# A change to a kernel

A Trainium2 kernel in Tile for eight cores. Each change is traced through the code before it is run; then its result is given, and at the end why.

## The inputs

From the reference program:

~~~python
kernel_name = 'mk_perceiver_d1_seqx_r4_191c13'
~~~

The reference program's inputs, by name, type and shape, before any split over the cores:

~~~text
x: bfloat16 [128, 32, 1024]
ctx_1024: bfloat16 [128, 257, 256]
mask_SxS2_ff0: bfloat16 [32, 257]
L0_attn_Lambda_ri: bfloat16 [64, 2]
L0_attn_p_ri: bfloat16 [64, 2]
L0_attn_q_ri: bfloat16 [64, 2]
L0_attn_Vc_ri: bfloat16 [64, 64, 2]
L0_attn_Ct_ri: bfloat16 [1, 64, 2]
L0_attn_Bp: bfloat16 [64, 1]
L0_attn_D: bfloat16 [1]
L0_attn_log_step: bfloat16 [1]
L0_ffn_A_w: bfloat16 [512, 1024]
L0_ffn_B_w: bfloat16 [1024, 512]
L0_ffn_Wq_w: bfloat16 [16, 1024]
L0_ffn_keys: bfloat16 [64, 16]
~~~

## The kernel

This version passes the check below.

~~~python
import numpy as np
import ml_dtypes
import concourse.bass as bass
import concourse.tile as tile
from concourse import mybir
from concourse.kernels.custom_comms.operand import DstId, get_peer_info, remote_transfer
from concourse.libnrt import PhysicalAddress
A = mybir.AluOpType
F = mybir.ActivationFunctionType
AX = mybir.AxisListType
f32 = mybir.dt.float32
bf16 = mybir.dt.bfloat16
PSUM = bass.MemoryType.PSUM
NB = 16
NT = 4
EPS = 1e-5
def input_shard_spec():
    c = ("core_a", "core_b", "hbm")
    return {"x": (c, None, None), "ctx_1024": (c, None, None)}
def _consts():
    p = np.arange(128)
    ident = np.eye(128)
    onehot = (np.arange(256)[None, :] % 32 == p[:, None] % 32).astype(float)
    col = np.arange(32)
    indk = np.zeros((128, 4, 2, 32))
    for bi in range(4):
        for h in range(2):
            indk[:, bi, h, :] = col[None, :] == (bi * 8 + h * 4 + p[:, None] // 32)
    cb = np.concatenate([ident, onehot, indk.reshape(128, 256), np.kron(np.eye(4), np.eye(32)[::-1])], axis=1)
    k = np.arange(1024)
    phi = np.pi * k / 1024
    cos2 = np.cos(phi).reshape(2, 512)
    sin2 = np.sin(phi).reshape(2, 512)
    cosn = np.repeat(cos2, 64, axis=0)
    sinn = np.repeat(sin2, 64, axis=0)
    kk = 128 * np.arange(8)[None, :] + p[:, None]
    cosc = np.cos(np.pi * kk / 1024)
    ph = 2 * np.pi * kk[:, None, :] * (np.arange(8)[None, :, None] + 0.5) / 1024
    er, ei = np.cos(ph), np.sin(ph)
    e = np.zeros((128, 2, 8, 2, 8))
    e[:, 0, :, 0, :] = er
    e[:, 0, :, 1, :] = -ei
    e[:, 1, :, 0, :] = ei
    e[:, 1, :, 1, :] = er
    ang = 2 * np.pi * np.outer(p, p) / 128
    dc = np.cos(ang) / 1024
    ds = -np.sin(ang) / 1024
    tri = (p[:, None] < p[None, :]).astype(float)
    cf = np.concatenate([cosn, sinn, cosc, e.reshape(128, 256), dc, ds, tri], axis=1)
    return cb.astype(ml_dtypes.bfloat16), cf.astype(np.float32)
def kernel(tc, ins, outs):
    nc = tc.nc
    V, S, T, G = nc.vector, nc.scalar, nc.tensor, nc.gpsimd
    x, ctx, mask = ins["x"], ins["ctx_1024"], ins["mask_SxS2_ff0"]
    out = outs[0]
    cb_np, cf_np = _consts()
    cb_d = nc.inline_tensor(cb_np, name="const_b")
    cf_d = nc.inline_tensor(cf_np, name="const_f")
    from contextlib import ExitStack
    with ExitStack() as es:
        sb1 = es.enter_context(tc.tile_pool(name="sb1", bufs=1))
        sb2 = es.enter_context(tc.tile_pool(name="sb2", bufs=2))
        sb3 = es.enter_context(tc.tile_pool(name="sb3", bufs=3))
        psc = es.enter_context(tc.tile_pool(name="psc", bufs=2, space=PSUM))
        pmm = es.enter_context(tc.tile_pool(name="pmm", bufs=1, space=PSUM))
        pff = es.enter_context(tc.tile_pool(name="pff", bufs=1, space=PSUM))
        p1 = es.enter_context(tc.tile_pool(name="p1", bufs=1, space=PSUM))
        dr = es.enter_context(tc.tile_pool(name="dr", bufs=1, space=bass.MemoryType.DRAM))
        every = sb1.tile([128, 7, NT, 1024], bf16, name="every")
        xf = x[:, :, :].flatten_outer_dims()
        xt = [sb1.tile([128, 1024], bf16, name=f"x{t}") for t in range(NT)]
        cn = []
        def load_ctx(t, parts, extra=None):
            c = sb1.tile([128, 4, 2, 256], bf16, name=f"ctx{t}", tag="cx", bufs=3)
            cn.append(c)
            n = 4 // parts
            for i in range(parts):
                nc.sync.dma_start(
                    out=c[:, i * n:(i + 1) * n].rearrange("p b c f -> p b (c f)"),
                    in_=ctx[t * 4 + i * n:t * 4 + (i + 1) * n, 0:256, :].rearrange("b (p c) f -> p b (c f)", c=2))
                if extra is not None and i == 0:
                    nc.sync.dma_start(out=extra[:], in_=mask[:, :].unsqueeze(0).broadcast_to([4, 32, 257]))
        prm_b = sb1.tile([64, 6], bf16, name="prm_b")
        lam_b = sb1.tile([64, 2], bf16, name="lam_b")
        vc_b = sb1.tile([64, 64, 2], bf16, name="vc_b")
        bp_b = sb1.tile([64, 64], bf16, name="bp_b")
        ls_b = sb1.tile([64, 1], bf16, name="ls_b")
        d_b = sb1.tile([1, 1], bf16, name="d_b")
        cb = sb1.tile([128, 768], bf16, name="cb")
        cf = sb1.tile([128, 1672], f32, name="cf")
        warm = sb1.tile([1, 1], f32, name="warm")
        V.memset(warm[:], 0.0)
        v256 = sb1.tile([32, NT, 33], bf16, name="v256")
        V.memset(v256[:], 1.0)
        ctl = sb1.tile([NB, 256], bf16, name="ctl")
        nc.scalar.dma_start(out=xt[0][:, 512:1024], in_=xf[0:128, 512:1024])
        S.activation(warm[:], warm[:], F.Exp)
        nhalf = sb1.tile([128, 1], f32, name="nhalf")
        V.memset(nhalf[:], -0.5)
        mrep = sb1.tile([128, 257], bf16, name="mrep")
        nc.sync.dma_start(out=xt[0][:, 0:512], in_=xf[0:128, 0:512])
        nc.sync.dma_start(out=cb[:], in_=cb_d[:, :])
        load_ctx(0, 4, mrep)
        nc.scalar.dma_start(out=vc_b[:], in_=ins["L0_attn_Vc_ri"][:, :, :])
        nc.scalar.dma_start(out=bp_b[:], in_=ins["L0_attn_Bp"][:, :].rearrange("n o -> o n").broadcast_to([64, 64]))
        nc.scalar.dma_start(out=prm_b[:, 0:2], in_=ins["L0_attn_Ct_ri"][0, :, :])
        nc.scalar.dma_start(out=cf[:, 0:1024], in_=cf_d[:, 0:1024])
        nc.gpsimd.dma_start(out=prm_b[:, 2:4], in_=ins["L0_attn_q_ri"][:, :])
        nc.gpsimd.dma_start(out=prm_b[:, 4:6], in_=ins["L0_attn_p_ri"][:, :])
        nc.gpsimd.dma_start(out=lam_b[:], in_=ins["L0_attn_Lambda_ri"][:, :])
        nc.gpsimd.dma_start(out=ls_b[:], in_=ins["L0_attn_log_step"][:].unsqueeze(0).broadcast_to([64, 1]))
        nc.gpsimd.dma_start(out=ctl[:], in_=ctx[:, 256, :])
        def load_v256(eng, t):
            eng.dma_start(
                out=v256[:, t, 0:32],
                in_=ctx[t * 4:t * 4 + 4, 256, :].rearrange("b (g d) -> b g d", d=32))
        load_v256(nc.gpsimd, 0)
        ident = cb[:, 0:128]
        onehot = cb[:, 128:384]
        flip = cb[:, 640:768]
        indk = cb[:, 384:640].rearrange("p (b h c) -> p b h c", b=4, h=2)
        a_n = sb1.tile([128, 4, 1024], bf16, name="a_n")
        b_n = sb1.tile([128, 8, 512], bf16, name="b_n")
        wq = sb1.tile([16, 1024], bf16, name="wq")
        ky = sb1.tile([64, 16], bf16, name="ky")
        nc.sync.dma_start(out=xt[1][:], in_=xf[128:256, :])
        load_ctx(1, 1)
        nc.sync.dma_start(out=cf[:, 1024:1672], in_=cf_d[:, 1024:1672])
        nc.sync.dma_start(out=d_b[:], in_=ins["L0_attn_D"][:].unsqueeze(0))
        for t in range(1, NT):
            load_v256(nc.sync, t)
        nc.sync.dma_start(out=a_n[:], in_=ins["L0_ffn_A_w"][:, :].rearrange("(j p) m -> p j m", p=128))
        nc.sync.dma_start(out=wq[:], in_=ins["L0_ffn_Wq_w"][:, :])
        nc.sync.dma_start(out=ky[:], in_=ins["L0_ffn_keys"][:, :])
        nc.sync.dma_start(out=b_n[:], in_=ins["L0_ffn_B_w"][:, :].rearrange("(j p) m -> p j m", p=128))
        for t in range(2, NT):
            nc.sync.dma_start(out=xt[t][:], in_=xf[t * 128:(t + 1) * 128, :])
            load_ctx(t, 1)
        v33 = [sb1.tile([128, 4, 2, 8, 33], bf16, name=f"v33_{t}") for t in range(2)]
        for t in range(2):
            V.memset(v33[t][:, :, :, :, 32:33], 1.0)
        ones = sb1.tile([128, 1], bf16, name="ones")
        V.memset(ones[:], 1.0)
        mz = sb1.tile([128, 32], bf16, name="mz")
        V.memset(mz[:], 0.0)
        mrows = [sb1.tile([128, 128], bf16, name=f"mrow{i}") for i in range(2)]
        for m in mrows:
            V.memset(m[:], 0.0)
        crow = sb1.tile([128, 1024], bf16, name="crow")
        V.memset(crow[:], 0.0)
        k256 = sb1.tile([128, 2, NB], bf16, name="k256")
        def tail_keys():
            V.tensor_copy(mz[0:32, :], mrep[0:32, 256:257].broadcast_to([32, 32]))
            ptl = p1.tile([128, 2, NB], bf16, name="ptl", tag="tr")
            for h in range(2):
                T.transpose(ptl[:, h], ctl[:, h * 128:(h + 1) * 128], ident[0:NB, 0:NB])
            V.tensor_copy(k256[:], ptl[:])
        kd = sb1.tile([128, NT, 4, 2, 32], bf16, name="kd")
        vd = sb1.tile([32, 2, 4, 8, 33], bf16, name="vd")
        def tails_k(t):
            for h in range(2):
                (V if t == 0 else G).tensor_tensor(
                    kd[:, t, :, h, :], indk[:, :, h, :],
                    k256[:, h, t * 4:t * 4 + 4].unsqueeze(2).broadcast_to([128, 4, 32]), A.mult)
        def tails_v(t):
            G.tensor_tensor(
                vd[:, t % 2].rearrange("p b g e -> p (b g) e"),
                ident[0:32, 0:32].unsqueeze(2).broadcast_to([32, 32, 33]),
                v256[:, t, :].unsqueeze(1).broadcast_to([32, 32, 33]), A.mult)
        def rstd_of(mv, name, scale=1.0):
            ve = sb3.tile([128, 2], f32, name=name, tag="rstd")
            if scale == 1.0:
                V.tensor_scalar(ve[:, 0:1], mv[:, 1:2], EPS, None, A.add)
            else:
                V.tensor_scalar(ve[:, 0:1], mv[:, 1:2], EPS, scale, A.add, A.mult)
            G.tensor_tensor(ve[:, 1:2], ve[:, 0:1], nhalf[:], A.pow)
            return ve[:, 1:2]
        def stats(src, name):
            st = sb3.tile([128, 2, 6], f32, name=name + "s", tag="bst")
            for i in range(2):
                V.bn_stats(st[:, i], src[:, i * 512:(i + 1) * 512])
            mv = sb3.tile([128, 2], f32, name=name + "m", tag="bmv")
            V.bn_aggr(mv[:], st[:])
            return mv
        rcs = sb1.tile([128, 16, 8], f32, name="rcs")
        xp, qT, et, kT, ex, an, x1T = {}, {}, {}, {}, {}, {}, {}
        qs = {}
        def q_stats(t):
            mv = stats(xt[t], f"q{t}")
            rs = rstd_of(mv, f"qr{t}", 32.0)
            xp[t] = sb2.tile([128, 2, 4, 4, 32], bf16, name="xp", bufs=3)
            for h in range(2):
                (V if t == 0 else G).tensor_copy(xp[t][:, h], xt[t][:, h * 512:(h + 1) * 512].rearrange("p (g r d) -> p r g d", g=4, r=4))
            qs[t] = (mv, rs)
        def q_norm(t):
            mv, rs = qs[t]
            qn = sb2.tile([128, 1024], bf16, name="qn", bufs=1)
            V.tensor_scalar(qn[:], xp[t][:].rearrange("p h r g d -> p (h r g d)"), mv[:, 0:1], rs, A.subtract, A.mult)
            qs[t] = qn
        def q_trans(t):
            pq = p1.tile([128, 2, 4, 128], bf16, name="pq", tag="tr")
            qv = qs[t][:].rearrange("p (h r k) -> p h r k", h=2, r=4)
            for h in range(2):
                for r in range(4):
                    T.transpose(pq[:, h, r], qv[:, h, r], ident)
            qT[t] = sb2.tile([128, 2, 4, 128], bf16, name="qT")
            V.tensor_copy(qT[t][:, 0], pq[:, 0])
            S.copy(qT[t][:, 1], pq[:, 1])
        def q_tail(t, safe=False):
            pe = p1.tile([32, 128], f32, name="pe", tag="tr")
            T.matmul(pe[:], lhsT=mz[:], rhs=onehot[:, 0:128], start=True, stop=False)
            for bi in range(4):
                for h in range(2):
                    T.matmul(pe[:].rearrange("p (r s) -> p r s", r=4), lhsT=kd[:, t, bi, h, :],
                             rhs=qT[t][:, h, :, bi * 32:bi * 32 + 32], start=False, stop=(bi == 3 and h == 1 and not safe))
            if safe:
                for bi in range(4):
                    T.matmul(pe[:], lhsT=place[:, 24 - 8 * bi:56 - 8 * bi], rhs=nmT[4 * t + bi][0:8, :], start=False,
                             stop=(bi == 3))
            et[t] = sb2.tile([32, 128], bf16, name="et")
            S.activation(et[t][:], pe[:], F.Exp)
        def keys(i):
            t, bi = divmod(i, 4)
            pk = p1.tile([128, 2, 256], bf16, name="pk", tag="tr")
            for h in range(2):
                for c in range(2):
                    T.transpose(pk[:, h, c * 128:(c + 1) * 128], cn[t][:, bi, c, h * 128:(h + 1) * 128], ident)
            kT[i] = sb2.tile([128, 2, 256], bf16, name="kT", bufs=3)
            (S.copy if i in (2, 4) else V.tensor_copy)(kT[i][:], pk[:])
        def vals(i):
            t, bi = divmod(i, 4)
            G.tensor_copy(v33[t % 2][:, bi, :, :, 0:32], cn[t][:, bi].rearrange("p c (g d) -> p c g d", d=32))
        pss = {}
        def scores(i, safe=False):
            t, bi = divmod(i, 4)
            ps = [psc.tile([128, 2, 2, 2, 128], f32, name="ps") for _ in range(2)]
            for c in range(2):
                for g in range(4):
                    lo = 32 * g
                    T.matmul(ps[g // 2][:, g % 2, :, c, :], lhsT=mrep[lo:lo + 32, c:256:2],
                             rhs=onehot[lo:lo + 32, :].rearrange("p (h k) -> p h k", h=2),
                             start=(c == 0), stop=False, skip_group_check=True)
            for c in range(2):
                for h in range(2):
                    for g in range(4):
                        lo = 32 * g
                        T.matmul(ps[g // 2][:, g % 2, h, c, :].rearrange("p (r s) -> p r s", r=4),
                                 lhsT=kT[i][lo:lo + 32, h, c * 128:(c + 1) * 128],
                                 rhs=qT[t][lo:lo + 32, h, :, bi * 32:bi * 32 + 32],
                                 start=False, stop=(c == 1 and h == 1 and not safe), skip_group_check=True)
            if safe:
                for c in range(2):
                    for h in range(2):
                        for g in range(4):
                            T.matmul(ps[g // 2][:, g % 2, h, c, :], lhsT=select[:, 4 * h + g, :], rhs=nmT[i][:],
                                     start=False, stop=(c == 1 and h == 1), skip_group_check=True)
            pss[i] = ps
        def expo(i, gp):
            e = sb3.tile([128, 2, 2, 2, 128], bf16, name="e", bufs=4)
            S.activation(e[:], pss[i][gp][:], F.Exp)
            ex[i, gp] = e
        nmT = {}
        place = select = None
        def max_setup():
            nonlocal place, select
            place = sb1.tile([8, 56], bf16, name="place")
            V.memset(place[:], 0.0)
            V.tensor_copy(place[:, 24:32], ident[0:8, 0:8])
            select = sb1.tile([128, 8, 128], bf16, name="select", tag="s4a")
            V.tensor_copy(select[:], ident[:, 0:8].unsqueeze(2).broadcast_to([128, 8, 128]))
        def maxes(i):
            t, bi = divmod(i, 4)
            qb = sb1.tile([128, 2, 4, 32], bf16, name="qb", tag="s4b")
            V.tensor_copy(qb[:], qT[t][:, :, :, bi * 32:bi * 32 + 32])
            m8 = sb1.tile([128, 8], f32, name="m8", tag="s4c")
            for h in range(2):
                for g in range(4):
                    lo = 32 * g
                    pm = p1.tile([128, 257], f32, name="pmax", tag="pv")
                    for c in range(2):
                        T.matmul(pm[:, c * 128:(c + 1) * 128], lhsT=onehot[lo:lo + 32, 0:128],
                                 rhs=mrep[lo:lo + 32, c:256:2], start=(c == 0), stop=False, skip_group_check=True)
                    T.matmul(pm[:, 256:257], lhsT=onehot[lo:lo + 32, 0:128], rhs=mrep[lo:lo + 32, 256:257],
                             start=False, stop=False, skip_group_check=True)
                    lq = qb[lo:lo + 32, h].rearrange("p r s -> p (r s)")
                    T.matmul(pm[:, 0:256], lhsT=lq, rhs=kT[i][lo:lo + 32, h, :], start=False, stop=False,
                             skip_group_check=True)
                    T.matmul(pm[:, 256:257], lhsT=lq, rhs=k256[lo:lo + 32, h, i:i + 1], start=False, stop=True,
                             skip_group_check=True)
                    V.tensor_reduce(m8[:, 4 * h + g:4 * h + g + 1], pm[:], AX.X, A.max)
            mb = sb1.tile([128, 8], bf16, name="m8b", tag="s4d")
            V.tensor_scalar(mb[:], m8[:], -1.0, None, A.mult)
            pt = p1.tile([8, 128], bf16, name="pmt", tag="tr")
            T.transpose(pt[:], mb[:], ident)
            nmT[i] = sb1.tile([128, 128], bf16, name=f"nmT{bi}", tag=f"nmT{bi}")
            V.memset(nmT[i][:], 0.0)
            V.tensor_copy(nmT[i][0:8, :], pt[:])
        pvs = {}
        def values(i, gp):
            t, bi = divmod(i, 4)
            if gp == 0:
                pv = pvs[i] = p1.tile([128, 8, 33], f32, name="pv", tag="pv")
                T.matmul(pv[:], lhsT=et[t][:], rhs=vd[:, t % 2, bi], start=True, stop=False, skip_group_check=True)
            pv = pvs[i]
            for g2 in range(2):
                for h in range(2):
                    g = h * 4 + gp * 2 + g2
                    for c in range(2):
                        T.matmul(pv[:, g, :], lhsT=ex[i, gp][:, g2, h, c, :], rhs=v33[t % 2][:, bi, c, g, :],
                                 start=False, stop=(gp == 1 and g2 == 1 and h == 1 and c == 1),
                                 skip_group_check=True)
            if gp == 0:
                return
            rc = rcs[:, i]
            V.reciprocal(rc, pv[:, :, 32])
            an[i] = sb1.tile([128, 8, 32], bf16, name=f"an{bi}", tag=f"an{bi}", bufs=2)
            V.tensor_tensor(an[i][:], pv[:, :, 0:32], rc.unsqueeze(2).broadcast_to([128, 8, 32]), A.mult)
        toep = sb1.tile([128, 1024], bf16, name="toep")
        def s4_gen():
            cosn, sinn = cf[:, 0:512], cf[:, 512:1024]
            cosc = cf[:, 1024:1032]
            ec = cf[:, 1032:1288].rearrange("p (o i) -> p o i", o=16)
            dc, ds = cf[:, 1288:1416], cf[:, 1416:1544]
            tri = cf[:, 1544:1672]
            eye2 = sb1.tile([64, 128], f32, name="eye2")
            G.tensor_copy(eye2[:].rearrange("p (c j) -> p c j", c=2),
                          ident[0:64, 0:64].unsqueeze(1).broadcast_to([64, 2, 64]))
            w = sb1.tile([64, 128], f32, name="s4w")
            G.tensor_tensor(w[:].rearrange("p (c j) -> p c j", c=2),
                            vc_b[:].rearrange("p j c -> p c j"),
                            bp_b[:].unsqueeze(1).broadcast_to([64, 2, 64]), A.mult)
            X = sb1.tile([64, 2, 2], f32, name="s4X")
            Y = sb1.tile([64, 2, 2], f32, name="s4Y")
            V.tensor_reduce(Y[:, 0, :], w[:].rearrange("p (c j) -> p c j", c=2), AX.X, A.add)
            G.tensor_copy(X[:], prm_b[:, 0:4].rearrange("p (a c) -> p a c", a=2))
            G.tensor_copy(Y[:, 1, :], prm_b[:, 4:6])
            prm = sb1.tile([64, 20], f32, name="prm")
            t1 = sb1.tile([64, 2, 2, 2], f32, name="s4t1")
            t2 = sb1.tile([64, 2, 2, 2], f32, name="s4t2")
            for i, tt in ((0, t1), (1, t2)):
                G.tensor_tensor(tt[:].rearrange("p a b c -> p a (b c)"),
                                X[:, :, i:i + 1].broadcast_to([64, 2, 4]),
                                Y[:].rearrange("p b c -> p (b c)").unsqueeze(1).broadcast_to([64, 2, 4]), A.mult)
            vm = prm[:, 0:16].rearrange("p (m a b c) -> p m a b c", m=2, a=2, b=2)
            G.tensor_tensor(vm[:, 0, :, :, 0], t1[:, :, :, 0], t2[:, :, :, 1], A.add)
            G.tensor_tensor(vm[:, 0, :, :, 1], t1[:, :, :, 1], t2[:, :, :, 0], A.subtract)
            G.tensor_copy(vm[:, 1, :, :, 0], vm[:, 0, :, :, 1])
            G.tensor_scalar(vm[:, 1, :, :, 1], vm[:, 0, :, :, 0], -1.0, None, A.mult)
            G.tensor_scalar(prm[:, 16:17], lam_b[:, 0:1], -1.0, None, A.mult)
            G.tensor_copy(prm[:, 17:18], lam_b[:, 1:2])
            ex = sb1.tile([64, 1], f32, name="s4ex")
            S.activation(ex[:], ls_b[:], F.Exp, scale=-1.0)
            G.tensor_scalar(prm[:, 18:19], ex[:], 2.0, None, A.mult)
            yield
            pp = pmm.tile([128, 19], f32, name="pp", tag="mm")
            T.matmul(pp[:], lhsT=eye2[:], rhs=prm[:, 0:19], start=True, stop=True)
            pm = sb1.tile([128, 19], f32, name="pm")
            V.tensor_copy(pm[:], pp[:])
            a = sb1.tile([128, 512], f32, name="s4a")
            b = sb1.tile([128, 512], f32, name="s4b")
            c = sb1.tile([128, 512], f32, name="s4c")
            d = sb1.tile([128, 512], f32, name="s4d")
            S.activation(a[:], cosn, F.Copy, scale=pm[:, 16:17])
            S.activation(c[:], cosn, F.Copy, scale=pm[:, 17:18])
            V.scalar_tensor_tensor(b[:], sinn, pm[:, 18:19], c[:], A.mult, A.subtract)
            yield
            S.activation(c[:], a[:], F.Square)
            S.activation(d[:], b[:], F.Square)
            V.tensor_tensor(d[:], d[:], c[:], A.add)
            yield
            ts = sb1.tile([128, 8, 8], f32, name="s4ts")
            pt = [pmm.tile([128, 4, 8], f32, name="pt0", tag="mm"), pff.tile([128, 4, 8], f32, name="pt1", tag="ff")]
            def recip(q):
                cols = slice(q * 128, (q + 1) * 128)
                V.reciprocal(c[:, cols], d[:, cols])
                G.tensor_tensor(a[:, cols], a[:, cols], c[:, cols], A.mult)
                G.tensor_tensor(b[:, cols], b[:, cols], c[:, cols], A.mult)
            def fold(q):
                for ab, part in ((a, slice(0, 8)), (b, slice(8, 16))):
                    for h in range(2):
                        lo = 64 * h
                        T.matmul(pt[h][:, q, :], lhsT=ab[lo:lo + 64, q * 128:(q + 1) * 128], rhs=pm[lo:lo + 64, part],
                                 start=(q == 0 and ab is a), stop=(q == 3 and ab is b), skip_group_check=True)
            recip(0)
            yield
            recip(1)
            yield
            recip(2)
            fold(0)
            yield
            recip(3)
            fold(1)
            yield
            fold(2)
            yield
            fold(3)
            for h in range(2):
                V.tensor_copy(ts[:, h * 4:h * 4 + 4, :], pt[h][:])
            z = sb1.tile([128, 12, 8], f32, name="s4z")
            ar = sb1.tile([128, 2, 8], f32, name="s4ar")
            def tx(i):
                return ts[:, :, 2 * i:2 * i + 2].rearrange("p o c -> p c o")
            def both(v):
                return v.unsqueeze(1).broadcast_to([128, 2, 8])
            def m(o, p, q, op=A.mult):
                G.tensor_tensor(o, p, q, op)
            m(z[:, 0:2], tx(3), both(cosc))
            G.tensor_scalar(z[:, 0], z[:, 0], 1.0, None, A.add)
            m(z[:, 4:6], tx(1), both(ts[:, :, 4]))
            m(z[:, 6:8], tx(1), both(ts[:, :, 5]))
            m(z[:, 2:4], z[:, 0:2], z[:, 0:2])
            m(z[:, 8], z[:, 4], z[:, 7], A.subtract)
            m(z[:, 9], z[:, 5], z[:, 6], A.add)
            m(z[:, 2], z[:, 2], z[:, 3], A.add)
            m(z[:, 4:6], z[:, 8:10], both(z[:, 0]))
            V.reciprocal(z[:, 3], z[:, 2])
            m(z[:, 6:8], z[:, 8:10], both(z[:, 1]))
            m(z[:, 8], z[:, 4], z[:, 7], A.add)
            m(z[:, 9], z[:, 5], z[:, 6], A.subtract)
            m(z[:, 2], z[:, 3], cosc)
            m(z[:, 8:10], z[:, 8:10], both(z[:, 2]))
            m(ar[:], tx(0), z[:, 8:10], A.subtract)
            pb = sb1.tile([128, 16, 16], f32, name="s4pb")
            G.tensor_tensor(pb[:], ec, ar[:].rearrange("p a b -> p (a b)").unsqueeze(1).broadcast_to([128, 16, 16]),
                            A.mult)
            yield
            bs = sb1.tile([128, 16], f32, name="s4bs")
            V.tensor_reduce(bs[:], pb[:], AX.X, A.add)
            pkk = pmm.tile([128, 8], f32, name="pkk", tag="mm")
            T.matmul(pkk[:], lhsT=dc, rhs=bs[:, 0:8], start=True, stop=False)
            T.matmul(pkk[:], lhsT=ds, rhs=bs[:, 8:16], start=False, stop=True)
            ks = sb1.tile([128, 8], f32, name="ks")
            V.tensor_copy(ks[:], pkk[:])
            V.tensor_tensor(ks[0:1, 0:1], ks[0:1, 0:1], d_b[:], A.add)
            kb = sb1.tile([128, 8], bf16, name="kb")
            V.tensor_copy(kb[:], ks[:])
            kpad = dr.tile([1, 1536], bf16, name="kpad")
            zr = sb1.tile([1, 512], bf16, name="zr")
            G.memset(zr[:], 0.0)
            nc.sync.dma_start(out=kpad[:, 0:512], in_=zr[:])
            nc.sync.dma_start(out=kpad[0, 512:1536].rearrange("(p e) -> p e", e=8), in_=kb[:])
            base = kpad[:]
            hank = sb1.tile([128, 1024], bf16, name="hank", tag="s4d")
            for g in range(4):
                src = bass.AP(base.tensor, base.offset + 512 - 31 - 128 * g, [[1, 32], [1, 1024]])
                nc.sync.dma_start(out=hank[32 * g:32 * g + 32, :], in_=src)
            cs = sb1.tile([128, 4, 8], f32, name="cs")
            G.tensor_copy(cs[:, 0], kb[:])
            for j, st in enumerate((1, 2, 4)):
                G.tensor_copy(cs[:, j + 1, 0:st], cs[:, j, 0:st])
                G.tensor_tensor(cs[:, j + 1, st:8], cs[:, j, st:8], cs[:, j, 0:8 - st], A.add)
            yield
            pc = pmm.tile([128, 1], f32, name="pc", tag="mm")
            T.matmul(pc[:], lhsT=tri, rhs=cs[:, 3, 7:8], start=True, stop=True)
            cr = sb1.tile([128, 1], f32, name="cr")
            V.tensor_copy(cr[:], pc[:])
            crb = sb1.tile([128, 8], bf16, name="crb")
            V.tensor_scalar(crb[:], cs[:, 3], cr[:], None, A.add)
            nc.sync.dma_start(out=crow[0:1, :].rearrange("a (p e) -> a p e", e=8), in_=crb[:])
            for h in range(2):
                ph = pmm.tile([128, 512], f32, name="ph", tag="mm")
                T.matmul(ph[:], lhsT=flip, rhs=hank[:, h * 512:(h + 1) * 512], start=True, stop=True)
                (S.copy if h else V.tensor_copy)(toep[:, h * 512:(h + 1) * 512], ph[:])
        def conv(po, lhs, h, last=True, part=None):
            n = 0 if part != 1 else 1
            for hh in range(h + 1) if part is None else (part,):
                for r in range(4):
                    off = 512 * (h - hh) - 32 * r
                    if off >= 0:
                        o, w = po[:, :], toep[:, off:off + 512]
                    else:
                        o, w = po[:, -off:512], toep[:, 0:512 + off]
                    T.matmul(o, lhsT=lhs(hh, r), rhs=w, start=(n == 0), stop=(last and hh == h and r == 3),
                             skip_group_check=True)
                    n += 1
        aT = sb1.tile([128, 8, 512], bf16, name="aT")
        bT = sb1.tile([128, 4, 1024], bf16, name="bT")
        wT = sb1.tile([128, 8, 64], bf16, name="wT")
        def weights_gen():
            ac = a_n
            am = sb1.tile([128, 8], f32, name="am")
            for j in range(4):
                S.activation(aT[:, 2 * j:2 * j + 2, :].rearrange("p a b -> p (a b)"), a_n[:, j], F.Copy, scale=-1.0 / 1024, accum_out=am[:, j:j + 1])
                yield
                pw = pff.tile([128, 8, 128], bf16, name="pw2", tag="ff")
                for i in range(8):
                    T.transpose(pw[:, i], b_n[:, i, j * 128:(j + 1) * 128], ident)
                V.tensor_scalar(bT[:, j, :], pw[:].rearrange("p j n -> p (j n)"), 2.0, None, A.mult)
                yield
            for j in range(4):
                V.tensor_scalar(ac[:, j], a_n[:, j], am[:, j:j + 1], None, A.add)
            yield
            for m2 in range(4):
                pw = pff.tile([128, 2, 4, 128], bf16, name="pw", tag="ff")
                for i in range(2):
                    for j in range(4):
                        T.transpose(pw[:, i, j], ac[:, j, (m2 * 2 + i) * 128:(m2 * 2 + i + 1) * 128], ident)
                S.copy(aT[:, m2 * 2:m2 * 2 + 2, :], pw[:].rearrange("p i j n -> p i (j n)"))
                yield
            pk = pff.tile([16, 64], bf16, name="pkey", tag="ff")
            T.transpose(pk[:], ky[:], ident[0:64, 0:64])
            kyT = sb1.tile([16, 64], bf16, name="kyT")
            V.tensor_copy(kyT[:], pk[:])
            wc = wq
            S.activation(wT[0:16].rearrange("p m e -> p (m e)"), wq[:, 0:512], F.Copy, scale=-1.0 / 1024, accum_out=am[0:16, 5:6])
            S.activation(wT[0:16].rearrange("p m e -> p (m e)"), wq[:, 512:1024], F.Copy, scale=-1.0 / 1024, accum_out=am[0:16, 6:7])
            V.tensor_tensor(am[0:16, 4:5], am[0:16, 5:6], am[0:16, 6:7], A.add)
            V.tensor_scalar(wc[:], wq[:], am[0:16, 4:5], None, A.add)
            yield
            pw = pff.tile([128, 8, 64], f32, name="pwt", tag="ff")
            for m in range(8):
                T.matmul(pw[:, m], lhsT=wc[:, m * 128:(m + 1) * 128], rhs=kyT[:], start=(m == 0), stop=(m == 7),
                         skip_group_check=True)
            V.tensor_copy(wT[:], pw[:])
        x2s, st2s = {}, {}
        def rest1(t):
            x1 = sb2.tile([128, 2, 4, 128], bf16, name="x1T")
            xv = xp[t][:].rearrange("p h r g d -> p h r (g d)")
            for h in range(2):
                px = pmm.tile([128, 4, 128], f32, name="px", tag="mm")
                for r in range(4):
                    T.matmul(px[:, r, :], lhsT=xv[:, h, r], rhs=ident, start=(r == 0), stop=False,
                             skip_group_check=True)
                for bi in range(4):
                    T.matmul(px[:, :, bi * 32:bi * 32 + 32],
                             lhsT=an[4 * t + bi][:, h * 4:h * 4 + 4, :],
                             rhs=ident.rearrange("p (r s) -> p r s", r=4), start=False, stop=(bi == 3),
                             skip_group_check=True)
                S.copy(x1[:, h], px[:])
                yield
            x1s = sb2.tile([128, 1024], bf16, name="x1s", bufs=2)
            st = sb3.tile([128, 2, 6], f32, name="c_st", tag="bst")
            for h in range(2):
                pi = pmm.tile([128, 512], f32, name="pi", tag="mm")
                pv_ = pi[:].rearrange("p (g r d) -> p r g d", g=4, r=4)
                for r in range(4):
                    T.matmul(pv_[:, r], lhsT=x1[:, h, r, :], rhs=ident.rearrange("p (g d) -> p g d", g=4),
                             start=(r == 0), stop=(r == 3), skip_group_check=True)
                S.copy(x1s[:, h * 512:(h + 1) * 512], pi[:])
                V.bn_stats(st[:, h], x1s[:, h * 512:(h + 1) * 512])
                if h == 0:
                    yield
            mv = sb3.tile([128, 2], f32, name="c_mv", tag="bmv")
            V.bn_aggr(mv[:], st[:])
            mb = sb2.tile([128, 1], bf16, name="mb")
            V.tensor_scalar(mb[:], mv[:, 0:1], -1.0, None, A.mult)
            rs = rstd_of(mv, f"cr{t}")
            yield
            x2 = x2s[t] = sb2.tile([128, 1024], bf16, name="x2", bufs=2)
            st2 = sb3.tile([128, 2, 6], f32, name="f_st", tag="bst2", bufs=2)
            for h in range(2):
                p = pmm.tile([128, 512], f32, name="po", tag="mm")
                conv(p, lambda hh, r: x1[:, hh, r, :], h, last=False, part=0)
                if h == 0:
                    mean_row(t, mb)
                yield
                if h == 1:
                    conv(p, lambda hh, r: x1[:, hh, r, :], h, last=False, part=1)
                T.matmul(p[:], lhsT=mrows[t % 2][:], rhs=crow[:, h * 512:(h + 1) * 512], start=False, stop=True,
                         skip_group_check=True)
                V.scalar_tensor_tensor(x2[:, h * 512:(h + 1) * 512], p[:], rs, x1s[:, h * 512:(h + 1) * 512],
                                       A.mult, A.add)
                V.bn_stats(st2[:, h], x2[:, h * 512:(h + 1) * 512])
                if h == 0:
                    yield
            st2s[t] = st2
        def mean_row(t, mb):
            pm_ = p1.tile([1, 128], f32, name="pmean", tag="tr")
            T.matmul(pm_[:], lhsT=mb[:], rhs=ident, start=True, stop=True)
            V.tensor_copy(mrows[t % 2][0:1, :], pm_[:])
        def rest2(t, send=None, store=None):
            x2 = x2s[t]
            u2T = sb2.tile([128, 8, 128], bf16, name="u2T", bufs=1)
            pu = pff.tile([128, 8, 128], bf16, name="pu", tag="ff")
            for m in range(8):
                T.transpose(pu[:, m], x2[:, m * 128:(m + 1) * 128], ident)
            S.copy(u2T[:, 0:4], pu[:, 0:4])
            V.tensor_copy(u2T[:, 4:8], pu[:, 4:8])
            mv2 = sb3.tile([128, 2], f32, name="f_mv", tag="bmv2", bufs=2)
            V.bn_aggr(mv2[:], st2s[t][:])
            rs2 = rstd_of(mv2, f"fr{t}")
            yield
            psr = pff.tile([128, 64], f32, name="psr", tag="ff")
            for m in range(8):
                T.matmul(psr[:], lhsT=u2T[:, m], rhs=wT[:, m], start=(m == 0), stop=(m == 7))
            s0 = sb2.tile([128, 64], f32, name="s0")
            V.tensor_copy(s0[:], psr[:])
            yield
            r8 = sb2.tile([128, 16], f32, name="r8")
            s1 = sb2.tile([128, 64], f32, name="s1")
            s2 = sb2.tile([128, 64], f32, name="s2")
            nm = sb2.tile([128, 4], f32, name="nm")
            V.max(r8[:, 0:8], s0[:])
            V.scalar_tensor_tensor(nm[:, 0:1], r8[:, 0:1], -1.0, rs2, A.mult, A.mult)
            eg = sb2.tile([128, 64], f32, name="eg")
            S.activation(eg[:], s0[:], F.Exp, bias=nm[:, 0:1], scale=rs2)
            V.match_replace(s1[:], r8[:, 0:8], s0[:], -3e38)
            V.max(r8[:, 8:16], s1[:])
            V.match_replace(s2[:], r8[:, 8:16], s1[:], -3e38)
            gt = sb2.tile([128, 64], f32, name="gt")
            V.scalar_tensor_tensor(gt[:], s2[:], -3e38, eg[:], A.is_le, A.mult, accum_out=nm[:, 1:2])
            V.reciprocal(nm[:, 2:3], nm[:, 1:2])
            V.tensor_tensor(nm[:, 3:4], nm[:, 2:3], rs2, A.mult)
            pz = pff.tile([128, 512], f32, name="pz", tag="ff")
            for m in range(4):
                T.matmul(pz[:], lhsT=u2T[:, m], rhs=aT[:, m], start=(m == 0), stop=False)
            yield
            for m in range(4, 8):
                T.matmul(pz[:], lhsT=u2T[:, m], rhs=aT[:, m], start=False, stop=(m == 7))
            zg = sb2.tile([128, 64, 8], bf16, name="zg")
            V.scalar_tensor_tensor(zg[:], pz[:].rearrange("p (e k) -> p e k", k=8), nm[:, 3:4],
                                   gt[:].unsqueeze(2).broadcast_to([128, 64, 8]), A.mult, A.mult)
            yield
            zf = zg[:].rearrange("p e k -> p (e k)")
            pzt = pff.tile([128, 4, 128], bf16, name="pzt", tag="ff")
            for n in range(4):
                T.transpose(pzt[:, n], zf[:, n * 128:(n + 1) * 128], ident)
            zT = sb2.tile([128, 4, 128], bf16, name="zT")
            V.tensor_copy(zT[:], pzt[:])
            yield
            o = sb2.tile([128, 1024], bf16, name="o")
            for h in range(2):
                pf = pff.tile([128, 512], f32, name="pf", tag="ff")
                for n in range(4):
                    T.matmul(pf[:], lhsT=zT[:, n], rhs=bT[:, n, h * 512:(h + 1) * 512], start=(n == 0), stop=(n == 3))
                V.tensor_tensor(o[:, h * 512:(h + 1) * 512], pf[:], x2[:, h * 512:(h + 1) * 512], A.add)
                if t == NT - 1 and store is not None:
                    send(t, o, h, NT - 1 + h)
                    store()
                yield
            if t < NT - 1 or store is None:
                send(t, o, slice(0, 2), t)
        of = out[:, :, :].flatten_outer_dims().rearrange("(r t p) (h f) -> t p r h f", r=8, p=128, h=2)
        late = []
        total = []
        flags = sb1.tile([128, 8, 1], f32, name="flags")
        redo = nc.dram_tensor("redo", [8, 128, NT * 1024], bf16, kind="Internal")
        phys = {}
        for k in range(128):
            pa = PhysicalAddress.from_phys(k)
            phys[pa.to_logical()] = pa
        with tc.collective(replica_groups=[list(range(8))], shared_outs=[every[:], flags[:], redo[:]], sems=NT + 3) as cc, \
                tc.manual_schedule():
            def send(t, o, h, k):
                cols = slice(0, 1024) if isinstance(h, slice) else slice(h * 512, (h + 1) * 512)
                pat = of[t].rearrange("p r h f -> p r (h f)")[:, :, cols]
                if k == 0:
                    cc.wait_entry_barrier(synchronizes=[every[:]])
                for arm in tc.SwitchCoreId([mybir.EngineType.Pool], n=128):
                    rank = arm.logical % 8
                    base = arm.logical - rank
                    if rank:
                        peer = get_peer_info(arm.pa, phys[base])
                        cc.remote_dma_fused([remote_transfer(
                            dst_ids=[DstId(rid=phys[base].rid, pnc=phys[base].pnc)],
                            dma_engine_mask=peer.peer_dma_mask, remote_sem=cc.sems[k].sem,
                            src=o[:, cols], dst=every[:, rank - 1, t, cols])])
                late.append((k, pat, o[:, cols], every[:, :, t, cols]))
            def store():
                while late:
                    k, pat, own, got = late.pop(0)
                    for arm in tc.SwitchCoreId([mybir.EngineType.Pool, mybir.EngineType.SP], n=128):
                        if arm.logical % 8 == 0:
                            inc = sum(get_peer_info(phys[arm.logical + q], arm.pa).peer_dma_mask.bit_count()
                                      for q in range(1, 8))
                            cc.wait_inc(cc.sems[k], inc, acquire=[got])
                            nc.sync.dma_start(out=pat[:, 0], in_=own)
                            nc.sync.dma_start(out=pat[:, 1:8], in_=got)
            def nxt(it):
                return next(it, None)
            s4 = s4_gen()
            wts = weights_gen()
            q_stats(0)
            q_norm(0)
            keys(0)
            nxt(s4)
            q_trans(0)
            vals(0)
            r1 = r2 = iter(())
            s4_at = {(0, 1), (0, 3), (1, 1), (1, 3), (2, 1), (2, 3), (3, 1), (3, 3), (5, 1), (7, 1)}
            def s4_step(i, p):
                if (i, p) in s4_at:
                    nxt(s4)
            for i in range(27):
                t, bi = divmod(i, 4)
                live = i < 16
                if live:
                    scores(i)
                if i == 0:
                    tail_keys()
                    tails_k(0)
                s4_step(i, 1)
                nxt(r1)
                if live:
                    expo(i, 0)
                if i == 1:
                    q_tail(0)
                    tails_v(0)
                if i + 1 < 16:
                    keys(i + 1)
                    vals(i + 1)
                if 4 <= i < 9:
                    nxt(wts)
                nxt(r2)
                if bi == 3 and t + 1 < NT:
                    q_trans(t + 1)
                if 1 <= i <= 16:
                    values(i - 1, 0)
                s4_step(i, 3)
                if bi == 1:
                    for _ in r1:
                        pass
                    r1 = rest1(t - 1) if 1 <= t <= 4 else iter(())
                nxt(r1)
                if live:
                    expo(i, 1)
                if 1 <= i <= 16:
                    values(i - 1, 1)
                if 4 <= i < 9:
                    nxt(wts)
                s4_step(i, 4)
                if bi == 1:
                    for _ in r2:
                        pass
                    r2 = rest2(t - 2, send, store) if 2 <= t <= 5 else iter(())
                nxt(r2)
                if 4 <= i < 9:
                    nxt(wts)
                if bi == 0 and 0 < t < NT:
                    q_tail(t)
                if bi == (1 if t else 0) and t + 1 < NT:
                    q_stats(t + 1)
                if bi == 2 and t + 1 < NT:
                    q_norm(t + 1)
                if bi == 3 and t + 1 < NT:
                    tails_k(t + 1)
                    tails_v(t + 1)
                if i == 16:
                    c1 = sb1.tile([128, 128], f32, name="c1", tag="s4a")
                    c2 = sb1.tile([128, 128], f32, name="c2", tag="s4b")
                    bad = sb1.tile([128, 2], f32, name="bad")
                    rf = rcs[:].rearrange("p i g -> p (i g)")
                    V.tensor_scalar(c1[:], rf, 1e-15, None, A.is_ge)
                    V.scalar_tensor_tensor(c2[:], rf, 1e15, c1[:], A.is_le, A.mult, accum_out=bad[:, 0:1])
                    V.tensor_scalar(bad[:, 0:1], bad[:, 0:1], -1.0, 128.0, A.mult, A.add)
                    on = sb1.tile([128, 128], f32, name="on", tag="s4c")
                    V.memset(on[:], 1.0)
                if i == 17:
                    pb = p1.tile([128, 1], f32, name="pbad", tag="tr")
                    T.matmul(pb[:], lhsT=on[:], rhs=bad[:, 0:1], start=True, stop=True)
                    V.tensor_copy(bad[:, 1:2], pb[:])
                if i == 18:
                    inc = cc.remote_dma_broadcast_einops(flags[:], bad[:, 1:2], remote_sem=cc.sems[NT + 1],
                                                         repeat="R p f -> S p R f")
                    cc.wait_inc(cc.sems[NT + 1], inc, acquire=[flags[:]])
                if i == 22:
                    fm = sb1.tile([128, 1], f32, name="fm")
                    V.tensor_reduce(fm[:], flags[:].rearrange("p r f -> p (r f)"), AX.X, A.max)
                    fi = sb1.tile([128, 1], mybir.dt.int32, name="fi")
                    V.tensor_copy(fi[:], fm[:])
                if bi == 2:
                    store()
            for _ in r2:
                pass
            store()
            anybad = nc.values_load(fi[0:1, 0:1], min_val=0, max_val=16384)
            with tc.If(anybad > 0):
                max_setup()
                del cn[:]
                for t in range(NT):
                    load_ctx(t, 1)
                    q_stats(t)
                    q_norm(t)
                    q_trans(t)
                    tails_k(t)
                    tails_v(t)
                    for i in range(4 * t, 4 * t + 4):
                        keys(i)
                        maxes(i)
                    q_tail(t, True)
                    for i in range(4 * t, 4 * t + 4):
                        keys(i)
                        vals(i)
                        scores(i, True)
                        for gp in range(2):
                            expo(i, gp)
                        for gp in range(2):
                            values(i, gp)
                    for _ in rest1(t):
                        pass
                    def resend(t, o, h, k):
                        return cc.remote_dma_broadcast_einops(
                            redo[:, :, t * 1024:(t + 1) * 1024], o[:], remote_sem=cc.sems[NT + 2],
                            repeat="R p f -> S R p f")
                    o_t = []
                    for _ in rest2(t, lambda *a: o_t.append(a)):
                        pass
                    total.append(resend(*o_t[0]))
                cc.wait_inc(cc.sems[NT + 2], sum(total), acquire=[redo[:, :, :]])
                for t in range(NT):
                    nc.sync.dma_start(out=of[t].rearrange("p r h f -> p r (h f)"),
                                      in_=redo[:, :, t * 1024:(t + 1) * 1024].rearrange("r p f -> p r f"))
~~~

## The check

Each version is built for the chip and then run in the instruction-level simulator with its race detector on. The run must end, and the outputs must be finite and agree with the reference within bounds. A version can fail by a data race, a semaphore race, a deadlock, NaN or inf, wrong values, a read of memory that it has not written, or a refusal by the build. The simulator fills memory that was never written with NaN and refuses most reads of bytes that still belong to an earlier tile. Tile gives a tile its slot at its first write; tiles of one tag take their slots in the order in which the code first writes them, while other ready work may be reordered; a deadlock over slots is found when the kernel is built.

## Change 1, to the kernel above

~~~diff
--- before.py
+++ after.py
@@ -204,8 +204,7 @@
                 for r in range(4):
                     T.transpose(pq[:, h, r], qv[:, h, r], ident)
             qT[t] = sb2.tile([128, 2, 4, 128], bf16, name="qT")
-            V.tensor_copy(qT[t][:, 0], pq[:, 0])
-            S.copy(qT[t][:, 1], pq[:, 1])
+            V.tensor_copy(qT[t][:], pq[:])
         def q_tail(t, safe=False):
             pe = p1.tile([32, 128], f32, name="pe", tag="tr")
             T.matmul(pe[:], lhsT=mz[:], rhs=onehot[:, 0:128], start=True, stop=False)
@@ -226,7 +225,7 @@
                 for c in range(2):
                     T.transpose(pk[:, h, c * 128:(c + 1) * 128], cn[t][:, bi, c, h * 128:(h + 1) * 128], ident)
             kT[i] = sb2.tile([128, 2, 256], bf16, name="kT", bufs=3)
-            (S.copy if i in (2, 4) else V.tensor_copy)(kT[i][:], pk[:])
+            V.tensor_copy(kT[i][:], pk[:])
         def vals(i):
             t, bi = divmod(i, 4)
             G.tensor_copy(v33[t % 2][:, bi, :, :, 0:32], cn[t][:, bi].rearrange("p c (g d) -> p c g d", d=32))
@@ -360,12 +359,12 @@
             b = sb1.tile([128, 512], f32, name="s4b")
             c = sb1.tile([128, 512], f32, name="s4c")
             d = sb1.tile([128, 512], f32, name="s4d")
-            S.activation(a[:], cosn, F.Copy, scale=pm[:, 16:17])
-            S.activation(c[:], cosn, F.Copy, scale=pm[:, 17:18])
+            G.tensor_scalar(a[:], cosn, pm[:, 16:17], None, A.mult)
+            V.tensor_scalar(c[:], cosn, pm[:, 17:18], None, A.mult)
             V.scalar_tensor_tensor(b[:], sinn, pm[:, 18:19], c[:], A.mult, A.subtract)
             yield
-            S.activation(c[:], a[:], F.Square)
-            S.activation(d[:], b[:], F.Square)
+            G.tensor_tensor(c[:], a[:], a[:], A.mult)
+            V.tensor_tensor(d[:], b[:], b[:], A.mult)
             V.tensor_tensor(d[:], d[:], c[:], A.add)
             yield
             ts = sb1.tile([128, 8, 8], f32, name="s4ts")
@@ -479,16 +478,28 @@
         def weights_gen():
             ac = a_n
             am = sb1.tile([128, 8], f32, name="am")
-            for j in range(4):
+            def centre(j):
                 S.activation(aT[:, 2 * j:2 * j + 2, :].rearrange("p a b -> p (a b)"), a_n[:, j], F.Copy, scale=-1.0 / 1024, accum_out=am[:, j:j + 1])
-                yield
+            def b_part(j):
                 pw = pff.tile([128, 8, 128], bf16, name="pw2", tag="ff")
                 for i in range(8):
                     T.transpose(pw[:, i], b_n[:, i, j * 128:(j + 1) * 128], ident)
                 V.tensor_scalar(bT[:, j, :], pw[:].rearrange("p j n -> p (j n)"), 2.0, None, A.mult)
+            for j in range(3):
+                centre(j)
                 yield
+            b_part(0)
+            yield
+            centre(3)
+            yield
+            b_part(1)
+            yield
             for j in range(4):
                 V.tensor_scalar(ac[:, j], a_n[:, j], am[:, j:j + 1], None, A.add)
+            yield
+            b_part(2)
+            yield
+            b_part(3)
             yield
             for m2 in range(4):
                 pw = pff.tile([128, 2, 4, 128], bf16, name="pw", tag="ff")
@@ -677,7 +688,7 @@
             q_trans(0)
             vals(0)
             r1 = r2 = iter(())
-            s4_at = {(0, 1), (0, 3), (1, 1), (1, 3), (2, 1), (2, 3), (3, 1), (3, 3), (5, 1), (7, 1)}
+            s4_at = {(0, 4), (1, 4), (2, 1), (2, 4), (3, 1), (3, 4), (4, 1), (4, 4), (5, 4), (7, 1)}
             def s4_step(i, p):
                 if (i, p) in s4_at:
                     nxt(s4)
@@ -689,13 +700,13 @@
                 if i == 0:
                     tail_keys()
                     tails_k(0)
+                    tails_v(0)
                 s4_step(i, 1)
                 nxt(r1)
                 if live:
                     expo(i, 0)
                 if i == 1:
                     q_tail(0)
-                    tails_v(0)
                 if i + 1 < 16:
                     keys(i + 1)
                     vals(i + 1)
~~~

### Trace

**Step 1, hunks.**
- H1: `q_trans` evacuates `pq` with one `V.tensor_copy(qT[t][:], pq[:])` instead of a V half and an S half. Touches p1 tag `tr` and sb2 `qT`.
- H2: `keys` always copies `pk` on V. Touches `kT`, 3 slots.
- H3: `s4_gen` scales `a` with `G.tensor_scalar`, `c` with `V.tensor_scalar`; the squares become `G.tensor_tensor` into `c` and `V.tensor_tensor` into `d`.
- H4: `weights_gen` is split into `centre(j)` and `b_part(j)` in a new order. Touches `aT`, `am`, `a_n`, `bT`, pff tag `ff`.
- H5: `s4_at` moves most steps later. Touches pmm tag `mm`, pff tag `ff`, `toep`, `crow`.
- H6: `tails_v(0)` moves from i=1 to i=0. Touches `vd[:, 0]`, `v256`.

**Step 2, H1.** `pq` is [128, 2, 4, 128] bf16: 2·4·128·2 = 2048 bytes, one bank. Eight transposes fill every [128, 128] block before the copy, and source and destination shapes agree. The destination is SBUF, so the PSUM narrow-write rule is not touched. With the S reader gone, `pq` is released by V alone. `qT` has readers in `scores`, `q_tail` and `maxes`, all later in the code.

**Step 3, H2.** `pk` is [128, 2, 256] bf16, 1024 bytes, fully written by four transposes. For i=2 and i=4 only the engine changes; `scores(i)` still reads `kT[i]` after this copy. Closed by `V.tensor_copy(kT[i][:], pk[:])`.

**Step 4, H3 operands.** Does any Pool operand lie in PSUM? `a`, `c`, `pm`, `cosn` are sb1 tiles; `V.tensor_copy(pm[:], pp[:])` brings the PSUM result over first, so the ban on GpSimd touching PSUM is respected. `pm[:, 16:17]` is f32, [128, 1], an SBUF per-partition scalar. Elsewhere the Pool `tensor_scalar` calls use immediates only. The Trainium skill does not list a prohibition of a pointer scalar on Pool, and the printed lines do not settle it; this remains a small doubt. The argument order (out, in, scalar, None, op) matches the other calls. All 128 partitions start at 0 on both sides, so the V instructions have inputs in one quadrant.

Values: `F.Copy` with scale equals the multiplication, and `F.Square` equals x·x, all f32.

**Step 5, H3 order.** `c` is written by V, read by V in `scalar_tensor_tensor` for `b`, then overwritten by G. Can G overwrite too early? This is a tracked WAR on a pool tile, and Tile generates the semaphore from access history; no raw address is involved. Then V computes `d = b*b`, and `d += c` waits on G. G reads `a` which G itself wrote at the same partitions, so each Q7 core reads only its own lanes; the warning about consecutive Pool instructions concerns other cores' partitions. `recip(q)` later rewrites `c[:, cols]` on V after V has read it. No inversion of order between G and V appears, since every dependency points backward in the code.

**Step 6, H4 count.** Old yields: 4·2 + 1 + 4 + 1 = 14, so 15 calls finish it. New yields: 3 centres, b0, centre 3, b1 (6), the `ac` loop (7), b2, b3 (9), four `m2` (13), key/`wc` (14). Again 15 calls. The callers give 3 per i for i = 4..8, which is 15. Thus `wT` is written by the last call at i=8, before `rest2(0)` starts at i=9.

**Step 7, H4 data.** Calls by trip: i=4: centre 0, 1, 2. i=5: b0, centre 3, b1. i=6: `ac`, b2, b3. i=7: m2 = 0, 1, 2. i=8: m2 = 3, key/`wc`, `pwt`. Is `am[:, 0:4]` complete at the `ac` loop? centre(3) is the second call of i=5, so yes. Does a scratch write of `aT` land over finished data? centre(j) writes `aT[:, 2j:2j+2]`, and the real `S.copy` into `aT` begins at i=7, after all four centres. centre reads `a_n` before the in-place add: centre(3) at i=5, add at i=6. `bT` is filled for j = 0..3 by i=6, well ahead of `rhs=bT[:, n, ...]`. The closures refer to `am` and `a_n` in scope.

**Step 8, H5 count.** `s4_gen` yields after: prm, b, d, recip 0, recip 1, recip 2/fold 0, recip 3/fold 1, fold 2, pb, cs: 10 yields, 11 calls. One upfront `nxt(s4)` plus ten pairs in the new set give 11. Each pair uses p of 1 or 4, and both `s4_step(i, 1)` and `s4_step(i, 4)` exist. Assignment: (0,4) pp; (1,4) squares; (2,1) recip 0; (2,4) recip 1; (3,1) fold 0; (3,4) fold 1; (4,1) fold 2; (4,4) fold 3 and `ts`; (5,4) pkk and DMAs; (7,1) toep.

**Step 9, H5 against tag `ff`.** `pt[1]` holds the single `ff` slot from fold 0 at (3,1) until the `ts` copies at (4,4). In the old weights order, `pw2` would have been first written at the second call of i=4, which precedes `s4_step(i, 4)`; its slot would then wait on a reader issued later. In the new order i=4 has only centres, which use no PSUM. The first `pw2` write is b_part(0) at i=5, after `V.tensor_copy(ts[:, h * 4:h * 4 + 4, :], pt[h][:])`. So H4 clears the cycle that H5 alone would make.

**Step 10, H5 against tag `mm`.** `pt[0]` is held from (3,1) to (4,4). `rest1(0)` is created at i=5 after `s4_step(5, 3)`, so its first `px` comes after. At i=5 that `px` (h=0) is drained by `S.copy(x1[:, h], px[:])` before the yield; then pkk at (5,4) takes the slot and is drained by `V.tensor_copy(ks[:], pkk[:])`. At i=6: `px` h=1, then `pi` h=0, both drained. At (7,1) `pc` and the `ph` tiles run ahead of `nxt(r1)`, which does `pi` h=1; the next `nxt(r1)` at i=7 starts `po`. `po` stays open over a yield, but s4 is finished by then. `conv` reads `toep` at i=7, after both halves are written; `crow` is DMA-written at (7,1) ahead of its matmul.

**Step 11, H5 tag s4d.** `hank` takes `d`'s slot at (5,4); the last reader of `d` is recip(3) at (3,4). `kpad` write and `hank` reads remain in the same step.

**Step 12, H6.** `tails_v(0)` reads `v256[:, 0, :]`, memset and then loaded by `load_v256(nc.gpsimd, 0)` in the preamble, and `ident`, loaded earlier. It writes all of `vd[:, 0]`, first read by `values(0, 0)` at i=1. `tails_v(2)` reuses that half at i=7; `values(3)`, its last earlier reader, is issued at i=4. On Pool the change delays `vals(1)` and the Pool work written after it; the input of `tails_v(0)` does not depend on i=1 work.

**Step 13, weighing.** No step produced a fault. The riskiest place is the single `ff` slot shared by `pt1` and `pw2`, closed by the order `for j in range(3): centre(j)` with b_part(0) at i=5, after (4,4). The residual doubt is the pointer scalar on Pool. The forecast is that the version passes.

Verdict before the run: it passes the check (chance of passing: 90 in 100).

### Result

The version passed the check.

## Why change 1 passed

A near version deadlocked:

~~~text
concourse.bass_interp.DeadlockException: Deadlock detected!
Tile pw2_627 (needed by I-628, InstMatmult from kernel.py::486) is waiting for a slot of tag 'ff' of pool 'pff' (bufs=1); all of that tag's slots are held by pt1_433.
If the tiles on a line above must be live at the same time, raise bufs= for their tag or give some of them another tag.
Core 0, ins I-629, InstMatmult from kernel.py::486 deadlocked waiting for instruction I-628, InstMatmult from kernel.py::486 to start in instruction I-629
Core 0, ins I-630, InstMatmult from kernel.py::486 deadlocked waiting for instruction I-629, InstMatmult from kernel.py::486 to start in instruction I-630
[cut]
~~~

From that version to this one:

~~~diff
--- before.py
+++ after.py
@@ -479,14 +479,26 @@
             ac = a_n
             am = sb1.tile([128, 8], f32, name="am")
-            for j in range(4):
+            def centre(j):
                 S.activation(aT[:, 2 * j:2 * j + 2, :].rearrange("p a b -> p (a b)"), a_n[:, j], F.Copy, scale=-1.0 / 1024, accum_out=am[:, j:j + 1])
-                yield
+            def b_part(j):
                 pw = pff.tile([128, 8, 128], bf16, name="pw2", tag="ff")
                 for i in range(8):
                     T.transpose(pw[:, i], b_n[:, i, j * 128:(j + 1) * 128], ident)
                 V.tensor_scalar(bT[:, j, :], pw[:].rearrange("p j n -> p (j n)"), 2.0, None, A.mult)
+            for j in range(3):
+                centre(j)
                 yield
+            b_part(0)
+            yield
+            centre(3)
+            yield
+            b_part(1)
+            yield
             for j in range(4):
                 V.tensor_scalar(ac[:, j], a_n[:, j], am[:, j:j + 1], None, A.add)
+            yield
+            b_part(2)
+            yield
+            b_part(3)
             yield
             for m2 in range(4):
~~~

The easiest place to break is the single slot of tag `ff` in pool `pff`, which has `bufs=1`. `pt1` takes it at its first matmul in `fold(0)` and gives it back only after `V.tensor_copy(ts[:, h * 4:h * 4 + 4, :], pt[h][:])`. The new `s4_at` puts `fold(0)` at (3, 1) and that copy at (4, 4).

The near version shares this `s4_at` but has the old loop, which alternates the `a_n` activation and `pw2`. Its second `nxt(wts)` at i=4 writes `pw2`, and in the code that call stands before `s4_step(i, 4)`. The transposes therefore wait on a copy written after them. The message names the slot: `pw2_627` waits for tag `ff`, "all of that tag's slots are held by pt1_433".

This version runs `for j in range(3):` with `centre(j)`, so all three calls at i=4 are activations that need no PSUM tile. The first `pw2` is `b_part(0)`, the first call of i=5, after the copy at (4, 4).

What closes the cycle is `fold(3)`, whose matmuls the copy needs: inside `tc.manual_schedule()` they are written after the transposes, so they queue behind them on TensorE. The printed lines of the message show the slot wait and matmuls waiting one behind another; the rest is cut. Both orders need 15 calls, three each for i=4 to 8, so `wT` is ready before `rest2(0)` at i=9.

The trace in hindsight. Step 9 decided it: it placed `pt1` from (3, 1) to (4, 4), put the old order's `pw2` in the second call of i=4, and named the cycle behind the near version's message. Steps 6, 8 and 10 recount correctly: 15 calls, 11 calls, and the `mm` tiles drained before their next user. Step 4 left open whether Pool takes the per-partition scalar in `G.tensor_scalar(a[:], cosn, pm[:, 16:17], None, A.mult)`; the build and the simulator accept it, while no chip run is shown. The passing version does not have the `ff` cycle.

To carry over. When steps of interleaved generators move, list for each one-slot PSUM tag the step of first write and the step of last read, and check that no other tile of that tag is first written between them.
